# A change to a kernel

A Trainium2 kernel in raw Bass. Each change is traced through the code before it is run; then its result is given, and at the end why.

## The inputs

From the reference program:

~~~python
kernel_name = 'mk_prb_d1_jaxref_r4_0e6463'
~~~

The reference program's inputs, by name, type and shape:

~~~text
L0_attn_x: float32 [4, 2048, 256]
L0_attn_Wq: float32 [256, 256]
L0_attn_Wk: float32 [256, 256]
L0_attn_Wv: float32 [256, 256]
L0_attn_Wo: float32 [256, 256]
L0_ffn_w_gate: float32 [704, 256]
L0_ffn_w_up: float32 [704, 256]
L0_ffn_w_down: float32 [256, 704]
~~~

## The kernel

This version passes the check below. Parts that the changes do not touch are left out, as marked.

~~~python
from contextlib import ExitStack
import numpy as np
import concourse.bass as bass
from concourse import mybir
from concourse.bass import ds
ALU = mybir.AluOpType
ACT = mybir.ActivationFunctionType
F32 = mybir.dt.float32
I32 = mybir.dt.int32
BF16 = mybir.dt.bfloat16
AX = mybir.AxisListType
P = 128
BATCH, SEQ, DIM, HEADS, INNER = 4, 2048, 256, 16, 704
HEAD = DIM // HEADS
KT = DIM // P
GROUP = 512
GT = GROUP // P
TILES = BATCH * SEQ // P
GROUPS = BATCH * SEQ // GROUP
HG = 4
HGS = HEADS // HG
GU = 2 * INNER
IT = -(-INNER // P)
# ... lines 24 to 27 left out
PARTS = 3
TERMS = PARTS * (PARTS + 1) // 2
ROWS = TERMS * HEAD
ROWS_M = ROWS + PARTS
VW = 2 * HEAD
QB = SEQ // GROUP
KB = SEQ // P
# ... lines 35 to 44 left out
        self.eng, self.sem, self.base, self.n = eng, sem, 0, 0
# ... lines 46 to 53 left out
def await_on(sp, passed, sem, value):
    sp.wait_ge(sem, value)
    sp.sem_inc(passed, 1)
MAGIC = 2.0 ** 22
def fp4_scaled(nc, link, src, amax, nscale, inv, scaled, between=None):
    shape = [src.shape[0], src.shape[1] // FP4_BLOCK, FP4_BLOCK]
    blocks = src.rearrange("p (n b) -> p n b", b=FP4_BLOCK)
    link(nc.vector.tensor_reduce(amax, blocks, AX.X, ALU.max, apply_absolute_value=True))
    if between is not None:
        between()
    link(nc.vector.tensor_scalar(nscale, amax, -1.0 / 6.0, -1e-12, ALU.mult, ALU.min))
    link(nc.vector.reciprocal(inv, nscale))
    return nc.vector.scalar_tensor_tensor(out=scaled.rearrange("p (n b) -> p n b", b=FP4_BLOCK), in0=blocks,
                                          scalar=-FP4_DOWN, in1=inv.unsqueeze(2).broadcast_to(shape),
                                          op0=ALU.mult, op1=ALU.mult)
def fp4_rounded(nc, link, scaled, magic, nscale, out, between=None):
    shape = [out.shape[0], out.shape[1] // FP4_BLOCK, FP4_BLOCK]
    link(nc.vector.scalar_tensor_tensor(out=scaled, in0=magic, scalar=1.25 * MAGIC, in1=scaled,
                                        op0=ALU.max, op1=ALU.add))
    link(nc.vector.scalar_tensor_tensor(out=scaled, in0=magic, scalar=1.25 * MAGIC, in1=scaled,
                                        op0=ALU.max, op1=ALU.subtract))
    if between is not None:
        between()
    return nc.vector.tensor_tensor(out.rearrange("p (n b) -> p n b", b=FP4_BLOCK),
# ... lines 78 to 84 stand in the diff
        def sem(name):
            return ctx.enter_context(nc.semaphore(name))
        gu = ctx.enter_context(nc.psum_tensor("gu", [P, 2, 3 * 512], F32))
        misc = ctx.enter_context(nc.psum_tensor("misc", [P, 2, 512], F32))
        wqkvT = sb("wqkvT_sb", [P, KT, 3 * DIM])
        wguT = sb("wguT", [P, KT, GU])
        wdT = sb("wdT", [P, IT, DIM])
        stats = sb("stats", [P, TILES, 6])
        mean = sb("mean", [P, TILES])
        std = sb("std", [P, TILES])
        var = sb("var", [P, TILES])
        rstd = sb("rstd", [P, TILES])
        nmr = sb("nmr", [P, TILES])
        stats1 = sb("stats1", [P, GT, 6])
        mean1, var1, std1, square1, rstd1, nmr1 = (sb(name, [P, GT]) for name in
                                                   ("mean1", "var1", "std1", "square1", "rstd1", "nmr1"))
        xn = sb("xn", [P, GT, DIM])
        xq = sb("xq", [P, GT, DIM])
# ... lines 103 to 107 left out
        amax = sb("amax", [P, 6 * DIM // FP4_BLOCK])
        scale = sb("scale", [P, 6 * DIM // FP4_BLOCK])
        inv = sb("inv", [P, 6 * DIM // FP4_BLOCK])
# ... lines 111 to 116 left out
        parts = sb("parts", [P, PARTS, 4, GROUP], BF16)
        vt = sb("vt", [P, HGS, GT, HG, VW])
        wd_raw = sb("wd_raw", [P, KT, INNER])
        wgu_raw = parts[:].rearrange("p a b c -> p (a b c)").bitcast(F32)[:, 0:GU // P * DIM].rearrange(
            "p (r k) -> p r k", k=DIM)
# ... lines 122 to 142 left out
        pool_passed = sem("pool_passed1")
        xn_ready = sem("xn_ready")
        scaled_ready = sem("scaled_ready")
        magic_ready = sem("magic_ready")
        xq_ready = sem("xq_ready")
        bank_full = [sem("bank_full0"), sem("bank_full1")]
        bank_free = [sem("bank_free0"), sem("bank_free1")]
        gu_full = sem("gu_full")
        gu_free = sem("gu_free")
        silu_ready = sem("silu_ready")
        hq_ready = sem("hq_ready")
        turned_ready = sem("turned_ready")
        cs_loaded = sem("cs_loaded")
        rope_ready = sem("rope_ready")
        part1_ready = sem("part1_ready")
# ... lines 158 to 164 stand in the diff
        sp_passed = sem("sp_passed1")
        block = ctx.enter_context(nc.Block())
        GU_ROWS = slice(0, 5), slice(5, GU // P)
        HALF, HALVES = GT // 2, 2
        QUANTISED = GT + HALVES
        ahead = [("x", 0), ("x", 1)] + [("qk", f) for f in range(4)]
        lead = [(*job, 0) for job in ahead] + [("v", 0, 0), ("xq", 0, 0), ("xq", 1, 0)] + [("wd", i, 0) for i in (0, 2, 4, 5)]
        BEFORE_XQ = lead.index(("xq", 0, 0))
        def turned_hidden(t):
            return [("h0", t, 0), ("h1", t, 0)]
        def jobs(more):
            step = [("gu", 0, 0), ("v", 1, 0), ("gu", 1, 0), ("gu", 2, 0), *turned_hidden(0), ("gu", 3, 0), ("v", 2, 0),
                    ("down", 0, 0), ("v", 3, 0), *turned_hidden(1), ("h0", 2, 0), ("x", 0, 1), ("h1", 2, 0), ("x", 1, 1),
                    ("down", 1, 0), ("qk", 0, 1), ("qk", 1, 1), ("qk", 2, 1), ("down", 2, 0), ("h0", 3, 0),
                    ("xq", 0, 1), ("h1", 3, 0), ("qk", 3, 1), ("v", 0, 1), ("down", 3, 0), ("xq", 1, 1)]
# ... lines 180 to 209 left out
        def _(sp):
            xr = d["x"].rearrange("(t p) k -> p t k", p=P)
            wr = d["w_gu"].rearrange("(r p) k -> p r k", p=P)
            sp.dma_start(x_all[:, 0:GT, :], xr[:, 0:GT, :]).then_inc(x_first, 16)
# ... lines 214 to 216 left out
            def angles(g):
                sp.dma_start(cs[:, 0, :], d["cos"][:, ds(g * GROUP, GROUP)]).then_inc(cs_loaded, 16)
                sp.dma_start(cs[:, 1, :], d["sin"][:, ds(g * GROUP, GROUP)]).then_inc(cs_loaded, 16)
            def store_part(g, p):
                for f in range(4):
                    first = HEAD // 2 * (f % 2)
                    place = (PARTS - 1 - p if f // 2 else p) * HEAD + first
                    dst = d["qkp"][f // 2, :, ds(g, 1), place:place + HEAD // 2].rearrange(
                        "h g e a c -> h (g e a) c")
                    sp.dma_start(dst, parts[:, p, f, :]).then_inc(parts_stored, 16)
            def group(g, more):
                if more:
                    await_on(sp, sp_passed, turned_ready, g + 2)
                    angles(g + 1)
                await_on(sp, sp_passed, part1_ready, g + 1)
                store_part(g, 0)
                for t in range(1, GT):
                    wait_taken(sp, g, more, ("v", t, 0))
                    sp.sem_inc(sp_passed, 1)
                sp.dma_start(d["vscr"][:, ds(g, 1)].rearrange("h g p c -> p (h g) c"),
                             vt[:].rearrange("p h t a b -> p h (t a b)")).then_inc(v_stored, 16)
                await_on(sp, sp_passed, part2_ready, g + 1)
                store_part(g, 1)
                await_on(sp, sp_passed, part3_ready, g + 2)
                store_part(g, 2)
            angles(0)
            for g in range(1, GROUPS):
                sp.dma_start(x_all[:, g * GT:(g + 1) * GT, :], xr[:, g * GT:(g + 1) * GT, :]).then_inc(x_loaded, 16)
# ... lines 245 to 252 stand in the diff
        def _(pe):
            def turn_gate(k):
                for r in range(GU // P):
                    mm = nc.tensor.transpose(gu[:, k, r * P:(r + 1) * P], wgu_raw[:, r, k * P:(k + 1) * P], identf[:])
                mm.then_inc(w_turned, 1)
            def job(g, more, kind, t, ahead):
                group = ahead if g is None else g + ahead
                if kind == "gu":
                    if t >= HALF:
                        wait_taken(pe, g - 1, True, ("xq", 1, 1))
                    pe.wait_ge(gu_free, group * GT + t + 1)
                    for c0 in range(0, GU, 512):
                        w = min(512, GU - c0)
                        for k in range(KT):
# ... lines 267 to 285 left out
                if kind in ("x", "xq"):
                    for c in range(KT * HALF):
                        src = (xn if kind == "x" else xq)[:, t * HALF + c % HALF, (c // HALF) * P:(c // HALF + 1) * P]
                        mm = nc.tensor.transpose(bank[:, c * P:(c + 1) * P], src, identf[:])
# ... lines 290 to 293 left out
                elif kind == "v":
                    for k in range(KT):
                        mm = nc.tensor.matmul(bank[:, 0:DIM], xT[:, k, t * P:(t + 1) * P],
                                              wqkvT[:, k, 2 * DIM:3 * DIM], start=(k == 0), stop=(k == KT - 1))
                elif kind == "wd":
                    for i in down_blocks(t):
                        w = min(P, INNER - i * P)
                        for k in range(KT):
                            c = (i - t) * DIM + k * P
                            mm = nc.tensor.transpose(bank[0:w, c:c + P], wd_raw[:, k, i * P:i * P + w], identf[:])
                elif kind in ("h0", "h1"):
                    for i in range(4) if kind == "h0" else range(4, IT):
                        mm = nc.tensor.transpose(bank[:, (i % 4) * P:(i % 4 + 1) * P],
                                                 hq[:, t % 2, i * P:(i + 1) * P], identf[:])
                else:
                    for i in range(IT):
                        mm = nc.tensor.matmul(bank[:, 0:DIM], hT[:, t % 2, i, :], wdT[:, i, :],
# ... lines 311 to 323 left out
            with pe.Fori(0, GROUPS - 1) as g:
                for kind, t, ahead in jobs(True):
                    job(g, True, kind, t, ahead)
            for kind, t, ahead in jobs(False):
                job(GROUPS - 1, False, kind, t, ahead)
        @block.scalar
        def _(act):
            def norm(g, t, scales=rstd1, biases=nmr1):
                nc.scalar.activation(xn[:, t, :], x_all[:, ds(g * GT + t, 1), :].rearrange("p a b -> p (a b)"),
# ... lines 333 to 336 left out
            act.dma_start(identf[:], d["identf"]).then_inc(qkv_loaded, 16)
# ... lines 338 to 342 left out
            def weight_magnitude(n):
                piece, room, magic_room, _ = weights[n]
# ... lines 345 to 350 left out
            def take(g, more, kind, t, ahead):
# ... lines 352 to 354 left out
                if kind in ("x", "xq"):
                    k0 = 0 if kind == "x" else KT
                    dst = xT[:, k0:k0 + KT, t * HALF * P:(t + 1) * HALF * P]
                    src = bank.rearrange("p (k c) -> p k c", c=HALF * P)
                elif kind == "qk":
                    if t == 0:
                        act.wait_ge(rest_ready, group + 1)
                    dst, src = raw[:, t, :], bank
                elif kind == "v":
                    if t == 0:
                        act.wait_ge(v_stored, group * 16 + 1)
                    dst = vt[:, :, t, :, 0:HEAD]
                    src = bank[:, 0:DIM].rearrange("p (g h e) -> p g h e", g=HGS, h=HG)
                elif kind == "wd":
# ... lines 369 to 371 left out
                    src = bank[0:w, 0:n * DIM].rearrange("p (a b) -> p a b", a=n)
                elif kind == "h0":
                    dst, src = hT[:, t % 2, 0:4, :], bank.rearrange("p (k c) -> p k c", c=P)
                else:
                    dst = hT[:, t % 2, 4:IT, :]
                    src = bank[:, 0:(IT - 4) * P].rearrange("p (k c) -> p k c", c=P)
                nc.scalar.copy(dst, src).then_inc(bank_free[bank_use(g, more, (kind, t, ahead))[0]], 1)
            def magnitude(n, par, w):
                act.wait_ge(scaled_ready, n + 1)
                nc.scalar.activation(magic[:, par, 0:w], scaled[:, par, 0:w], ACT.Abs, scale=MAGIC).then_inc(magic_ready, 1)
            def group(g, more):
                def taken(kind, *tiles, ahead=0):
                    for t in tiles:
                        if more or not ahead:
                            take(g, more, kind, t, ahead)
                def norms(*tiles):
                    for u in tiles:
                        if more:
                            norm(g + 1, u)
                def gate(t):
                    act.wait_ge(gu_full, g * GT + t + 1)
                    nc.scalar.activation(silu[:, t % 2, :], gu[:, t % 2, 0:INNER], ACT.Silu).then_inc(silu_ready, 1)
                def magnitude_h(t):
                    magnitude(g * QUANTISED + HALVES + t, t % 2, INNER)
                def magnitude_x(half):
                    if more:
                        magnitude(g * QUANTISED + HALVES + GT + half, half, HALF * DIM)
                if more:
# ... lines 400 to 411 stand in the diff
                magnitude_h(1)
                act.wait_ge(rope_ready, g + 2)
                act.wait_ge(parts_stored, g * (PARTS * 4 * 16) + 1)
                nc.scalar.copy(parts[:, 0, :, :], raw[:]).then_inc(part1_ready, 1)
                gate(3)
                magnitude_h(2)
                taken("v", 2)
                norms(3)
                taken("v", 3)
                taken("h0", 1)
                taken("h1", 1)
                taken("h0", 2)
                taken("x", 0, ahead=1)
                taken("h1", 2)
                magnitude_h(3)
                taken("x", 1, ahead=1)
                taken("qk", 0, ahead=1)
                magnitude_x(0)
                taken("qk", 1, ahead=1)
                act.wait_ge(rest_ready, g + 2)
                nc.scalar.copy(parts[:, 1, :, :], turned[:]).then_inc(part2_ready, 1)
                taken("qk", 2, ahead=1)
                taken("h0", 3)
                taken("xq", 0, ahead=1)
                taken("h1", 3)
                magnitude_x(1)
                taken("qk", 3, ahead=1)
                taken("v", 0, ahead=1)
                taken("xq", 1, ahead=1)
# ... lines 441 to 449 left out
            magnitude(0, 0, HALF * DIM)
            take_gate(0)
            magnitude(1, 1, HALF * DIM)
# ... lines 453 to 456 left out
            with act.Fori(0, GROUPS - 1) as g:
                group(g, True)
            group(GROUPS - 1, False)
        @block.gpsimd
        def _(pool):
            nc.gpsimd.memset(vt[:], 1.0).then_inc(vt_set, 1)
            for s, n in ((bank_free[0], 1), (bank_free[1], 1), (gu_free, 2), (turned_ready, 1), (rope_ready, 1),
                         (rest_ready, 1), (part3_ready, 1), (parts_stored, 1), (v_stored, 1)):
                pool.sem_inc(s, n)
            POOL_LINKS = 11
            def variance_and_scale(j):
# ... lines 468 to 470 left out
                def linked(ins):
                    done[0] = done[0] + 1
                    ins.then_inc(pool_link, 1)
                    await_on(pool, pool_passed, pool_link, done[0])
                await_on(pool, pool_passed, next_stats, j + 1)
# ... lines 476 to 480 left out
                linked(nc.gpsimd.tensor_scalar(v, v, 1.0 / DIM, None, ALU.mult))
                linked(nc.gpsimd.tensor_scalar(m, m, -0.5, None, ALU.mult))
                nc.gpsimd.tensor_tensor(v, v, q, ALU.add).then_inc(next_var, 1)
                await_on(pool, pool_passed, next_recip, j + 1)
# ... lines 485 to 489 left out
                await_on(pool, pool_passed, next_ln, j + 1)
            with pool.Fori(0, GROUPS - 1) as j:
                variance_and_scale(j)
        @block.vector
        def _(dve):
            link = Chain(dve, dve_chain)
            nc.vector.memset(hq[:, :, INNER:IT * P], 0.0).then_inc(pads_set, 1)
            def scale_w(n):
                piece, room, _, scales = weights[n]
# ... lines 499 to 508 left out
            def statistics(tiles):
                for t in tiles:
                    last = nc.vector.bn_stats(stats[:, t, :], x_all[:, t, :])
                link(last)
            def next_statistics(g):
                for t in range(GT):
                    last = nc.vector.bn_stats(stats1[:, t, :],
                                              x_all[:, ds(g * GT + t, 1), :].rearrange("p a b -> p (a b)"))
                last.then_inc(next_stats, 1)
            def variances(tiles):
# ... lines 519 to 525 left out
                nc.vector.tensor_scalar(v, v, 1.0 / DIM, LN_EPS, ALU.mult, ALU.add)
# ... lines 527 to 538 left out
            def scaled_to(n, par, src, between=None):
                w = src.shape[1]
                b = w // FP4_BLOCK
                fp4_scaled(nc, link, src, amax[:, 0:b], nscale[:, par, 0:b], inv[:, 0:b],
                           scaled[:, par, 0:w], between).then_inc(scaled_ready, 1)
            def rounded_to(n, par, out, between=None):
                w = out.shape[1]
                dve.wait_ge(magic_ready, n + 1)
                return fp4_rounded(nc, link, scaled[:, par, 0:w], magic[:, par, 0:w],
                                   nscale[:, par, 0:w // FP4_BLOCK], out, between)
# ... lines 549 to 573 left out
            def second_rest(g):
                dve.wait_ge(part1_ready, g + 1)
                nc.vector.tensor_tensor(turned[:], raw[:], parts[:, 0, :, :], ALU.subtract).then_inc(rest_ready, 1)
            def third_part(g):
                dve.wait_ge(part2_ready, g + 1)
                nc.vector.tensor_tensor(parts[:, 2, :, :], turned[:], parts[:, 1, :, :],
# ... lines 580 to 591 left out
            def add_down(g, more, t):
                b, _ = bank_use(g, more, ("down", t, 0))
                wait_full(dve, g, more, ("down", t, 0))
                xt = x_all[:, ds(g * GT + t, 1), :].rearrange("p a b -> p (a b)")
                nc.vector.tensor_tensor(xt, misc[:, b, 0:DIM], xt, ALU.add).then_inc(bank_free[b], 1)
# ... lines 597 to 614 left out
            dve.wait_ge(x_loaded, (GROUPS - 1) * 16)
# ... lines 616 to 618 left out
            first = link.n
            per_group = FP4_LINKS * (GT + 2) + 1
            def group(g, more, further):
                link.enter(g * per_group + first)
# ... lines 623 to 653 left out
            with dve.Fori(0, GROUPS - 2) as g:
                group(g, True, True)
            group(GROUPS - 2, True, False)
            group(GROUPS - 1, False, False)
def attention_plan():
    tiles, n = [], 0
    for qb in range(QB):
        for j in range(GT):
            for c in range(qb):
                for h in range(HG):
# ... lines 664 to 666 left out
            for h in range(0, HG, heads):
# ... lines 668 to 674 left out
    all_cost, first, spent = sum(cost(e) for e in tiles), 0, 0
    while spent < LEAD * all_cost:
        spent += cost(tiles[first])
        first += 1
    events = [(*t, 0) for t in tiles[first:]] + [(*t, 1) for t in tiles[:first]]
    steps = [(qb, kb, kb - 4 * qb if kb >= 4 * qb else None) for qb in range(QB) for kb in range(4 * qb + 4)]
    scores = []
    for n, (qb, kb, j) in enumerate(steps):
        for h in range(HG):
            if h == WEIGH_AT and n and n % WEIGH_STEPS == 0:
                scores += [("weigh", m, *steps[m]) for m in range(n - WEIGH_STEPS, n)]
            scores.append(("scores", HG * n + h, n, qb, kb, j))
    scores += [("weigh", m, *steps[m]) for m in range(n + 1 - WEIGH_STEPS, n + 1)]
    plan, rows, outs, scored, at = [], [], 0, 0, 0
    for letter in ORDER:
# ... lines 690 to 697 left out
        else:
            plan.append(events[at])
            at += 1
            if at < len(events) and events[at][0] == "top":
                rows.append(("row", *events[at][1:]))
                plan.append(events[at])
                at += 1
    assert scored == len(scores) and at == len(events) and outs == QB and not rows
    for qb in range(QB):
        start = next(n for n, e in enumerate(plan) if e[0] == "scores" and e[3] == qb)
        assert all((n < start) == (not e[2]) for n, e in enumerate(plan) if e[0] == "row" and e[1] == qb)
    return plan, len(steps)
def ring_places(plan, more):
    uses = [e for e in plan if e[0] in ("tile", "row") and (more or not e[-1])]
# ... lines 712 to 717 left out
SUM_ROWS, SPLIT, LAST = QB * HEADS, (BATCH - 2) * QB, (BATCH - 1) * QB
def load_sums(sp, d, dst, b, loaded):
    for qb in range(QB):
        src = d["oscr"][:, b * QB + qb].rearrange("h (k r) c -> h k r c", r=VW)[:, :, HEAD, :]
        sp.dma_start(dst[qb * HEADS:(qb + 1) * HEADS, :], src).then_inc(loaded, 16)
# ... lines 723 to 725 left out
    return [flat[:, n:n + KT * GROUP].rearrange("p (k c) -> p k c", c=GROUP) for n in range(0, flat.shape[1], KT * GROUP)]
def load_turned(eng, d, dst, g, k, loaded):
    for h in range(HGS // KT):
        src = d["oscr"][k * HGS // KT + h, g].rearrange("(k r) c -> k r c", r=VW)[:, 0:HEAD, :]
        rows = slice(h * HG * HEAD, (h + 1) * HG * HEAD)
        eng.dma_start(dst[rows, k, :], src).then_inc(loaded, 16)
def load_recips(eng, d, recips, b, loaded):
    for p in range(PARTS):
        eng.dma_start(recips[p * HEADS:(p + 1) * HEADS], d["rscr"][p, b].rearrange("q h c -> h q c")
                      ).then_inc(loaded, 16)
def split_recips(pool, nc, links, base, rest, parts):
    nc.gpsimd.tensor_copy(parts[0], rest).then_inc(links, 1)
    pool.wait_ge(links, base + 1)
    nc.gpsimd.tensor_tensor(rest, rest, parts[0], ALU.subtract).then_inc(links, 1)
    pool.wait_ge(links, base + 2)
# ... lines 741 to 747 stand in the diff
    PROB_SLOTS = PROB_STEPS * HG
    ROW_COLS, ROW_LANDS = HG * PARTS * GT, HG * 16
    ahead_places = {e: n for n, e in enumerate(e for e in plan if e[0] in ("tile", "row") and e[-1])}
    places = {more: ring_places(plan, more) for more in (True, False)}
    AHEAD_USES, USES = len(ahead_places), len(places[True])
    assert USES % TILE_SLOTS == 0
    last_step = {e[2]: e[1] for e in plan if e[0] == "weigh"}
    block_tiles = {qb: [e[1] for e in plan if e[0] == "tile" and e[2] == qb] for qb in range(QB)}
    first_tile = {qb: min(n) for qb, n in block_tiles.items()}
    last_tile = {qb: next(e for e in plan if e[0] == "tile" and e[1] == max(n)) for qb, n in block_tiles.items()}
    def place(it, more, e):
        if it is None:
            return ahead_places[e], ahead_places[e] % TILE_SLOTS
        n = AHEAD_USES + places[more][e]
        return it * USES + n, n % TILE_SLOTS
    with ExitStack() as ctx:
        def sb(name, shape, dtype=F32):
            return ctx.enter_context(nc.sbuf_tensor(name, shape, dtype))
        def sem(name):
            return ctx.enter_context(nc.semaphore(name))
        score = ctx.enter_context(nc.psum_tensor("score", [P, SCORE_SLOTS, GROUP], F32))
        acc = ctx.enter_context(nc.psum_tensor("acc", [P, GROUP], F32))
        tile = ctx.enter_context(nc.psum_tensor("tile", [P, TILE_SLOTS, GROUP], F32))
        qs = [qs0, sb("qs1", [P, HG, SEQ], BF16)]
        ks = [ks0, sb("ks1", [P, HG, SEQ], BF16)]
        pick = sb("pick", [PARTS * HEADS, DIM])
        vs = [sb(f"vs{i}", [P, QB, GT, HG, VW]) for i in range(2)]
        prob = sb("prob", [P, PROB_SLOTS, GROUP])
        top = sb("top", [P, GT, HG, QB])
        topm = sb("topm", [P, GT * HG])
        rest = sb("rest", [P, GT * HG])
        top_parts = sb("top_parts", [P, QB, P], BF16)
        row = sb("row", [ROW_COLS, QB, P], BF16)
        acc_sb = sb("acc_sb", [P, 2, GROUP])
        sum_parts = sb("sum_parts", [SUM_ROWS, PARTS, BATCH - 1, GROUP], BF16)
        identb = sb("identb", [P, P], BF16)
        maskb = sb("maskb", [P, P], BF16)
        mask = sb("mask", [P, GROUP])
        mask_loaded = sem("mask_loaded")
        identb_ready = sem("identb_ready")
# ... lines 788 to 794 stand in the diff
        pv_done = sem("pv_done")
        acc_taken = sem("acc_taken")
        tile_full = sem("tile_full")
        tile_taken = sem("tile_taken")
        dve_passed = sem("dve_passed")
        row_landed = [sem(f"row_landed{c}") for c in range(QB)]
        topm_ready = sem("topm_ready")
        top_ready = sem("top_ready")
        pool_links = sem("pool_links")
        pool_passed = sem("pool_passed")
        out_stored = [sem("out_stored0"), sem("out_stored1")]
        pick_loaded = sem("pick_loaded")
        pick_ready = sem("pick_ready")
        ahead_loaded = sem("ahead_loaded")
        recips_loaded = sem("recips_loaded")
        sums_loaded = sem("sums_loaded")
        recips_ready = sem("recips_ready")
        recips_split = sem("recips_split")
        recips_stored = sem("recips_stored")
        sp_passed = sem("sp_passed2")
# ... lines 815 to 839 stand in the diff
                dst = d["oscr"].rearrange("h g p c -> (h g) p c")[ds(it * QB + qb, 1)]
                sp.dma_start(dst.rearrange("a p c -> (a p) c"), acc_sb[:, qb % 2, :]).then_inc(out_stored[qb % 2], 16)
            def place_row(it, par, more, e):
                n, _ = place(it, more, e)
                await_on(sp, sp_passed, tile_taken, n + 1 + TILE_SLOTS)
                qb = e[1]
                for h in range(HG):
                    sp.dma_start(qs[par][ROWS:ROWS_M, h, qb * GROUP:(qb + 1) * GROUP],
                                 row[h * PARTS * GT:(h + 1) * PARTS * GT, qb, :]).then_inc(row_landed[qb], 16)
            for n, e in enumerate(e for e in plan if e[0] == "row" and e[-1]):
                place_row(None, 0, None, e)
                for c in (2 * n, 2 * n + 1):
                    load_chunk(1, c)
            assert n == 1
            v_load(1, 1)
            def keep_recips():
                await_on(sp, sp_passed, pick_ready, 1)
                await_on(sp, sp_passed, recips_split, 1)
                for p in range(PARTS):
                    sp.dma_start(batch_recips(d, p, slice(0, BATCH - 1)), sum_parts[:, p, :, :]).then_inc(recips_stored, 16)
                await_on(sp, sp_passed, recips_stored, PARTS * 16)
                for b in range(BATCH - 2):
                    load_recips(sp, d, recips[:, b * QB:(b + 1) * QB, :], b, recips_loaded)
            def iteration(it, par, more):
                last = QB - 1
                for e in plan:
                    if e[0] == "row" and (more or not e[-1]):
                        place_row(it, (par + e[-1]) % 2, more, e)
                        if more is False and e[1] == last - 1:
                            for stored in out_stored:
                                await_on(sp, sp_passed, stored, it * (QB // 2 * 16) + 1)
                            await_on(sp, sp_passed, scores_ready, it * HEAD_STEPS)
                            for b in range(BATCH - 1):
                                load_sums(sp, d, sums[:, b, :], b, sums_loaded)
                    elif e[0] == "out":
                        if more is False and e[1] == last:
                            keep_recips()
                        store(it, e)
                        if more is False and e[1] == last - 1:
                            for g, dst in enumerate(ahead):
                                for k in range(KT):
                                    load_turned(sp, d, dst, g, k, ahead_loaded)
                    elif e[0] == "scores" and e[1] % HG == HG - 1 and more is True:
# ... lines 883 to 892 stand in the diff
            with loop(nc, sp, ITERS // 2 - 1) as i:
                iteration(i * 2, 0, True)
                iteration(i * 2 + 1, 1, True)
            iteration(ITERS - 2, 0, 1)
            iteration(ITERS - 1, 1, False)
            await_on(sp, sp_passed, ahead_loaded, len(ahead) * HGS * 16)
            await_on(sp, sp_passed, recips_loaded, (BATCH - 2) * PARTS * 16)
            await_on(sp, sp_passed, out_stored[0], ITERS * QB // 2 * 16 + 1)
            await_on(sp, sp_passed, out_stored[1], ITERS * QB // 2 * 16 + 1)
        @block.tensor
        def _(pe):
            def tile_slot(it, more, e):
                n, slot = place(it, more, e)
                pe.wait_ge(tile_taken, n + 1)
                return tile[:, slot, :]
            def max_tile(it, more, i, par, e):
                _, n, qb, j, c, h0, heads, width, _ = e
                if first_tile[qb] == n:
                    pe.wait_ge(q_loaded[par][qb], i * (PARTS * 16) + PARTS * 16)
                    pe.wait_ge(k_loaded[par][qb], i * (PARTS * 16) + PARTS * 16)
                bank = tile_slot(it, more, e)
                q0, k0 = (GT * qb + j) * P, c * GROUP
                for h in range(heads):
                    mm = nc.tensor.matmul(bank[:, h * width:(h + 1) * width],
                                          qs[par][0:ROWS, h0 + h, q0:q0 + P], ks[par][0:ROWS, h0 + h, k0:k0 + width],
                                          start=(h == 0), stop=True, skip_group_check=True)
                mm.then_inc(tile_full, 1)
            def max_row(it, more, at, e):
                if it is None:
                    pe.wait_ge(identb_ready, 2)
                pe.wait_ge(top_ready, at * QB + e[1] + 1)
# ... lines 924 to 926 left out
            def scores(it, par, e):
                _, k, n, qb, kb, j = e
                h = k % HG
                if kb == 0 and h == 0:
# ... lines 931 to 935 left out
                mm = nc.tensor.matmul(bank[:, 0:width], ks[par][0:ROWS_M, h, kb * P:(kb + 1) * P],
                                      qs[par][0:ROWS_M, h, qb * GROUP + off:(qb + 1) * GROUP],
# ... lines 938 to 942 left out
            def weigh(it, i, par, e):
                _, n, qb, kb, j = e
                if n == 0:
                    pe.wait_ge(v_loaded[par], i * 16 + 16)
                if kb == 0:
                    pe.wait_ge(acc_taken, it * QB + qb + 1)
                pe.wait_ge(probs_ready, it * HEAD_STEPS + HG * (n + 1) + SCORE_SLOTS)
                off = 0 if j is None else j * P
                for h in range(HG):
                    mm = nc.tensor.matmul(acc[h * VW:(h + 1) * VW, off:GROUP], vs[par][:, kb // GT, kb % GT, h, :],
                                          prob[:, (HG * n + h) % PROB_SLOTS, 0:GROUP - off],
                                          start=(kb == 0), stop=True, skip_group_check=True)
                mm.then_inc(pv_done, 1)
            for e in plan:
                if e[0] == "tile" and e[-1]:
                    max_tile(None, None, 0, 0, e)
                elif e[0] == "row" and e[-1]:
                    max_row(None, None, 0, e)
            def iteration(it, i, par, more):
                for e in plan:
                    if e[0] == "scores":
                        scores(it, par, e)
                    elif e[0] == "weigh":
                        weigh(it, i, par, e)
                    elif e[0] == "tile" and (more or not e[-1]):
                        max_tile(it, more, i + (par + e[-1]) // 2, (par + e[-1]) % 2, e)
                    elif e[0] == "row" and (more or not e[-1]):
# ... lines 970 to 978 left out
        def _(act):
            act.dma_start(mask[:], d["mask"]).then_inc(mask_loaded, 16)
            act.dma_start(pick[:], d["spread"]).then_inc(pick_loaded, 16)
            nc.scalar.copy(identb[:], identf[:]).then_inc(identb_ready, 1)
# ... lines 983 to 985 left out
            nc.scalar.copy(pickb[:], pick[:]).then_inc(pick_ready, 1)
            def exponentials(it, e):
                _, k, n, qb, kb, j = e
                width = GROUP if j is None else GROUP - j * P
                if k % HG == 0:
                    act.wait_ge(pv_done, it * STEPS + n + 1)
                act.wait_ge(scores_ready, it * HEAD_STEPS + k + 1)
                nc.scalar.activation(prob[:, k % PROB_SLOTS, 0:width], score[:, k % SCORE_SLOTS, 0:width],
                                     ACT.Exp, scale=HEAD ** -0.5).then_inc(probs_ready, 1)
            def take_acc(it, e):
                act.wait_ge(pv_done, it * STEPS + e[1] + 1 + PROB_STEPS)
                qb = e[2]
                act.wait_ge(out_stored[qb % 2], it * (QB // 2 * 16) + qb // 2 * 16 + 1)
# ... lines 999 to 1008 left out
        def _(pool):
# ... lines 1010 to 1012 left out
            for par in range(2):
                nc.gpsimd.memset(ks[par][ROWS:P, :, :].rearrange("p h c -> p (h c)").bitcast(F32), ONE_PAIR
# ... lines 1015 to 1017 left out
            def split_maxima(number, qb):
                part = top_parts[:, qb, 0:ROW_COLS].rearrange("q (h p j) -> q j h p", p=PARTS, j=GT)
                m, r = (a[:].rearrange("p (j h) -> p j h", h=HG) for a in (topm, rest))
                done = number * TOP_LINKS
                await_on(pool, pool_passed, topm_ready, number + 1)
                nc.gpsimd.tensor_copy(part[:, :, :, 0], m).then_inc(pool_links, 1)
                await_on(pool, pool_passed, pool_links, done + 1)
                nc.gpsimd.tensor_tensor(r, m, part[:, :, :, 0], ALU.subtract).then_inc(pool_links, 1)
                await_on(pool, pool_passed, pool_links, done + 2)
                nc.gpsimd.tensor_copy(part[:, :, :, 1], r).then_inc(pool_links, 1)
                await_on(pool, pool_passed, pool_links, done + 3)
                nc.gpsimd.tensor_tensor(part[:, :, :, 2], r, part[:, :, :, 1], ALU.subtract).then_inc(top_ready, 1)
            def iteration(it, more):
                for e in plan:
                    if e[0] == "top" and (more or not e[-1]):
                        split_maxima((it + e[2]) * QB + e[1], e[1])
# ... lines 1034 to 1040 left out
            split_recips(pool, nc, pool_links, ITERS * QB * TOP_LINKS, sums, [sum_parts[:, p] for p in range(PARTS)]
                         ).then_inc(recips_split, 1)
        @block.vector
        def _(dve):
# ... lines 1045 to 1050 left out
            def reduce_tile(it, more, e):
                _, _, qb, j, c, h0, heads, width, _ = e
# ... lines 1053 to 1063 left out
            def maxima(it, more, number, qb):
                n, _ = place(it, more, last_tile[qb])
# ... lines 1066 to 1071 left out
            def take_row(it, more, e):
                nc.vector.tensor_copy(row[:, e[1], :], tile_bank(it, more, e)[0:ROW_COLS, 0:P]).then_inc(tile_taken, 1)
            for e in plan:
# ... lines 1075 to 1078 left out
                elif e[0] == "row" and e[-1]:
                    take_row(None, None, e)
            def iteration(it, more):
                for e in plan:
                    if e[0] == "tile" and (more or not e[-1]):
                        reduce_tile(it, more, e)
                    elif e[0] == "top" and (more or not e[-1]):
                        maxima(it, more, (it + e[2]) * QB + e[1], e[1])
                    elif e[0] == "row" and (more or not e[-1]):
# ... lines 1088 to 1093 left out
            dve.wait_ge(sums_loaded, (BATCH - 1) * QB * 16)
            nc.vector.reciprocal(sums, sums).then_inc(recips_ready, 1)
def out_projection(nc, d, x_all, woT, ahead, pickb, recips, out):
    FIRST = len(ahead)
    Y_SLOTS = 4
    with ExitStack() as ctx:
        def sb(name, shape, dtype=F32):
            return ctx.enter_context(nc.sbuf_tensor(name, shape, dtype))
        def sem(name):
            return ctx.enter_context(nc.semaphore(name))
        spread = ctx.enter_context(nc.psum_tensor("o_spread", [P, 2, KT, GROUP], F32))
        prod = ctx.enter_context(nc.psum_tensor("o_prod", [P, GT, 512], F32))
        later = sb("later", [P, (GROUPS - FIRST) * KT * GROUP])
        attT = ahead + turned_groups(later[:])
        last_recips = sb("last_recips", [PARTS * HEADS, GROUPS - SPLIT, GROUP], BF16)
        scaledT = [sb(f"scaledT{i}", [P, KT, GROUP]) for i in range(2)]
        y = [sb(f"y{i}", [P, GT, DIM]) for i in range(Y_SLOTS)]
        sums = sb("last_sums", [SUM_ROWS, GROUP])
        sum_parts = sb("last_parts", [SUM_ROWS, PARTS, GROUP], BF16)
        att_loaded = [sem(f"att_loaded{g}") for g in range(FIRST, GROUPS)]
# ... lines 1114 to 1124 left out
        block = ctx.enter_context(nc.Block())
        @block.sync
        def _(sp):
            rows = out.rearrange("(g t p) k -> g p t k", t=GT, p=P)
            load_sums(sp, d, sums[:], BATCH - 1, sums_loaded)
            load_recips(sp, d, last_recips[:, 0:QB, :], BATCH - 2, recips_loaded[0])
            for g in range(GROUPS):
                if g == 6:
                    sp.wait_ge(recips_split, 1)
                    for p in range(PARTS):
                        sp.dma_start(batch_recips(d, p, slice(BATCH - 1, BATCH)).rearrange("p b c -> p (b c)"),
                                     sum_parts[:, p, :]).then_inc(recips_stored, 16)
                if g == 8:
                    sp.wait_ge(recips_stored, PARTS * 16)
                    load_recips(sp, d, last_recips[:, QB:2 * QB, :], BATCH - 1, recips_loaded[1])
                sp.wait_ge(prod_taken, (g + 1) * GT)
                sp.dma_start(rows[g], y[g % Y_SLOTS][:]).then_inc(y_stored[g % Y_SLOTS], 16)
            for stored in y_stored:
                sp.wait_ge(stored, GROUPS // Y_SLOTS * 16)
        @block.scalar
        def _(act):
            for g in range(FIRST, GROUPS):
# ... lines 1147 to 1149 left out
        def _(pe):
            def spread_recips(g):
                if g >= SPLIT:
                    pe.wait_ge(recips_loaded[(g - SPLIT) // QB], PARTS * 16)
                if g >= 2:
                    pe.wait_ge(scaled_ready, (g - 1) * KT)
                recip = recips[:, g, :] if g < SPLIT else last_recips[:, g - SPLIT, :]
                for k in range(KT):
                    nc.tensor.matmul(spread[:, g % 2, k, :], pickb[:, k * P:(k + 1) * P], recip,
                                     start=True, stop=True).then_inc(spread_full, 1)
            def project(g, t):
# ... lines 1161 to 1163 left out
                for k in range(KT):
                    mm = nc.tensor.matmul(prod[:, t, 0:DIM], scaledT[g % 2][:, k, t * P:(t + 1) * P], woT[:, k, :],
# ... lines 1166 to 1168 left out
            for g in range(GROUPS):
                if g + 1 < GROUPS:
# ... lines 1171 to 1174 left out
        def _(pool):
            pool.wait_ge(recips_ready, GT)
            split_recips(pool, nc, split_links, 0, sums[:], [sum_parts[:, p, :] for p in range(PARTS)]
                         ).then_inc(recips_split, 1)
        @block.vector
        def _(dve):
# ... lines 1181 to 1191 left out
            for g in range(GROUPS):
                if g >= Y_SLOTS:
                    dve.wait_ge(y_stored[g % Y_SLOTS], g // Y_SLOTS * 16)
                for t in range(GT):
                    dve.wait_ge(prod_full, g * GT + t + 1)
                    nc.vector.tensor_tensor(y[g % Y_SLOTS][:, t, :], prod[:, t, 0:DIM], x_all[:, g * GT + t, :],
                                            ALU.add).then_inc(prod_taken, 1)
                if g + 2 < GROUPS:
                    scale(g + 2)
                if g < GT:
                    if not g:
                        dve.wait_ge(sums_loaded, QB * 16)
                    piece = sums[:, g * P:(g + 1) * P]
                    nc.vector.reciprocal(piece, piece).then_inc(recips_ready, 1)
def program(nc, d, out):
    d["qkp"] = nc.dram_tensor("qkp", [2, HGS, GROUPS, PARTS * HEAD, HG, GROUP], BF16).ap()
    d["vscr"] = nc.dram_tensor("vscr", [HGS, GROUPS, P, GT * HG * VW], F32).ap()
# ... lines 1209 to 1224 stand in the diff
    inv_freq = (1.0 / np.float32(10000.0) ** (np.arange(half, dtype=np.float32) / np.float32(half))).astype(np.float32)
    angle = (np.arange(SEQ, dtype=np.float32)[:, None] * inv_freq[None, :]).astype(np.float32)
    freq = np.arange(P) % (HG * half) // HG
    cos = np.cos(angle).astype(np.float32).T[freq]
    sin = np.sin(angle).astype(np.float32).T[freq]
    row, col = np.indices((P, P))
    mask = np.concatenate([np.zeros((P, GROUP - P)), np.where(col <= row, 0.0, MASK)], axis=1).astype(np.float32)
    part_head = np.arange(PARTS * HEADS) % HEADS
    head_of = np.arange(DIM) // HEAD
    spread = (part_head[:, None] == head_of[None, :]).astype(np.float32)
    return {"spread": spread, "cos": np.tile(cos, (1, BATCH)), "sin": np.tile(sin, (1, BATCH)).astype(np.float32), "mask": mask,
            "identf": np.eye(P, dtype=np.float32)}
def halves(w):
    half = HEAD // 2
    return np.asarray(w).reshape(HGS, HG, 2, half, DIM).transpose(2, 0, 3, 1, 4).reshape(DIM, DIM).T
def kernel(L0_attn_x, L0_attn_Wq, L0_attn_Wk, L0_attn_Wv, L0_attn_Wo, L0_ffn_w_gate, L0_ffn_w_up, L0_ffn_w_down):
    from concourse import bacc
    from concourse.bass_utils import run_bass_kernel_spmd
    a = {
        "x": np.asarray(L0_attn_x).reshape(BATCH * SEQ, DIM),
        "wqkvT": np.concatenate([halves(L0_attn_Wq), halves(L0_attn_Wk), np.asarray(L0_attn_Wv).T], axis=1),
        "woT": np.asarray(L0_attn_Wo).T,
# ... lines 1247 to 1254 left out
    out = nc.dram_tensor("out", (BATCH * SEQ, DIM), F32, kind="ExternalOutput").ap()
    program(nc, d, out)
    r = run_bass_kernel_spmd(nc, [{f"in_{k}": v for k, v in a.items()}], core_ids=[0])
    return r.results[0]["out"].reshape(BATCH, SEQ, DIM)
~~~

## The check

Each version is built for the chip and then run in the instruction-level simulator with its race detector on. The run must end, and the outputs must be finite and agree with the reference within bounds. A version can fail by a data race, a semaphore race, a deadlock, NaN or inf, wrong values, a read of memory that it has not written, or a refusal by the build. The simulator fills memory that was never written with NaN and refuses most reads of bytes that still belong to an earlier tile.

## Change 1, to the kernel above

~~~diff
--- before.py
+++ after.py
@@ -78,7 +78,15 @@
                                    scaled.rearrange("p (n b) -> p n b", b=FP4_BLOCK),
                                    nscale.unsqueeze(2).broadcast_to(shape), ALU.mult)
 FP4_LINKS = 5
-def norm_ffn_qkv(nc, d, x_all, woT, identf):
+def load_stack(sp, d, buf, which, it, c, loaded):
+    src = d["qkp"][which].rearrange("h g e a c -> (h g) e a c")[ds(it * QB + c, 1)].rearrange("a e h c -> (a e) h c")
+    row = 0
+    for parts in range(PARTS, 0, -1):
+        first = (PARTS - parts) * HEAD if which else 0
+        sp.dma_start(buf[row:row + parts * HEAD, :, c * GROUP:(c + 1) * GROUP],
+                     src[first:first + parts * HEAD]).then_inc(loaded, 16)
+        row += parts * HEAD
+def norm_ffn_qkv(nc, d, x_all, woT, identf, ks0, k0_loaded, parts_stored):
     with ExitStack() as ctx:
         def sb(name, shape, dtype=F32):
             return ctx.enter_context(nc.sbuf_tensor(name, shape, dtype))
@@ -158,7 +166,6 @@
         rest_ready = sem("rest_ready")
         part2_ready = sem("part2_ready")
         part3_ready = sem("part3_ready")
-        parts_stored = sem("parts_stored")
         v_stored = sem("v_stored")
         vt_set = sem("vt_set")
         pads_set = sem("pads_set")
@@ -245,8 +252,10 @@
             sp.dma_start(woT[:], d["woT"].rearrange("(t p) n -> p t n", p=P)).then_inc(wo_loaded, 16)
             with sp.Fori(0, GROUPS - 1) as g:
                 group(g, True)
+            await_on(sp, sp_passed, parts_stored, (GROUPS - 1) * PARTS * 4 * 16 + 1)
+            for c in range(QB):
+                load_stack(sp, d, ks0, 1, 0, c, k0_loaded[c])
             group(GROUPS - 1, False)
-            await_on(sp, sp_passed, parts_stored, GROUPS * PARTS * 4 * 16 + 1)
             await_on(sp, sp_passed, v_stored, GROUPS * 16 + 1)
             await_on(sp, sp_passed, wo_loaded, 16)
         @block.tensor
@@ -400,12 +409,12 @@
                     act.wait_ge(next_var, g + 1)
                     nc.scalar.activation(std1[:], var1[:], ACT.Sqrt).then_inc(next_std, 1)
                 gate(0)
+                taken("v", 1)
+                magnitude_h(0)
+                gate(1)
                 if more:
                     act.wait_ge(next_ln, g + 1)
                 norms(0, 1, 2)
-                taken("v", 1)
-                magnitude_h(0)
-                gate(1)
                 gate(2)
                 taken("h0", 0)
                 taken("h1", 0)
@@ -741,7 +750,7 @@
     nc.gpsimd.tensor_copy(parts[1], rest).then_inc(links, 1)
     pool.wait_ge(links, base + 3)
     return nc.gpsimd.tensor_tensor(parts[2], rest, parts[1], ALU.subtract)
-def attention(nc, d, identf, qs0, ks0, ahead, sums, pickb, recips):
+def attention(nc, d, identf, qs0, ks0, k0_loaded, parts_stored, ahead, sums, pickb, recips):
     plan, STEPS = attention_plan()
     HEAD_STEPS = HG * STEPS
     SCORE_SLOTS, TILE_SLOTS, PROB_STEPS = 3, 4, 2 * WEIGH_STEPS
@@ -788,7 +797,7 @@
         maskb_ready = sem("maskb_ready")
         ones_ready = sem("ones_ready")
         q_loaded = [[sem(f"q_loaded{i}_{c}") for c in range(QB)] for i in range(2)]
-        k_loaded = [[sem(f"k_loaded{i}_{c}") for c in range(QB)] for i in range(2)]
+        k_loaded = [k0_loaded, [sem(f"k_loaded1_{c}") for c in range(QB)]]
         v_loaded = [sem("v_loaded0"), sem("v_loaded1")]
         scores_ready = sem("scores_ready")
         probs_ready = sem("probs_ready")
@@ -815,25 +824,17 @@
         block = ctx.enter_context(nc.Block())
         @block.sync
         def _(sp):
-            def stack(buf, which, it, c, loaded):
-                src = d["qkp"][which].rearrange("h g e a c -> (h g) e a c")[ds(it * QB + c, 1)].rearrange(
-                    "a e h c -> (a e) h c")
-                row = 0
-                for parts in range(PARTS, 0, -1):
-                    first = (PARTS - parts) * HEAD if which else 0
-                    sp.dma_start(buf[row:row + parts * HEAD, :, c * GROUP:(c + 1) * GROUP],
-                                 src[first:first + parts * HEAD]).then_inc(loaded, 16)
-                    row += parts * HEAD
             def v_load(par, it):
                 src = d["vscr"].rearrange("h g p c -> (h g) p c")[ds(it * QB, QB)]
                 sp.dma_start(vs[par][:].rearrange("p g t h e -> p g (t h e)"),
                              src.rearrange("g p c -> p g c")).then_inc(v_loaded[par], 16)
             def load_chunk(it, c):
-                stack(qs[it], 0, it, c, q_loaded[it][c])
-                stack(ks[it], 1, it, c, k_loaded[it][c])
+                load_stack(sp, d, qs[it], 0, it, c, q_loaded[it][c])
+                load_stack(sp, d, ks[it], 1, it, c, k_loaded[it][c])
             for c in range(QB):
-                load_chunk(0, c)
+                load_stack(sp, d, qs[0], 0, 0, c, q_loaded[0][c])
             v_load(0, 0)
+            await_on(sp, sp_passed, parts_stored, GROUPS * PARTS * 4 * 16 + 1)
             def store(it, e):
                 qb = e[1]
                 await_on(sp, sp_passed, acc_taken, it * QB + qb + 2)
@@ -883,10 +884,10 @@
                         n, qb, kb = e[2:5]
                         if n == last_step[qb]:
                             await_on(sp, sp_passed, scores_ready, it * HEAD_STEPS + HG * (n + 1))
-                            stack(qs[par], 0, it + 2, qb, q_loaded[par][qb])
+                            load_stack(sp, d, qs[par], 0, it + 2, qb, q_loaded[par][qb])
                         if qb == last and kb % GT == GT - 1:
                             await_on(sp, sp_passed, scores_ready, it * HEAD_STEPS + HG * (n + 1))
-                            stack(ks[par], 1, it + 2, kb // GT, k_loaded[par][kb // GT])
+                            load_stack(sp, d, ks[par], 1, it + 2, kb // GT, k_loaded[par][kb // GT])
                 if more is True:
                     await_on(sp, sp_passed, pv_done, it * STEPS + STEPS + PROB_STEPS)
                     v_load(par, it + 2)
@@ -1209,16 +1210,18 @@
     d["oscr"] = nc.dram_tensor("oscr", [HGS, GROUPS, P, GROUP], F32).ap()
     d["rscr"] = nc.dram_tensor("rscr", [PARTS, BATCH, QB, HEADS, GROUP], BF16).ap()
     with nc.sbuf_tensor("x_all", [P, TILES, DIM], F32) as x_all, nc.sbuf_tensor("woT_sb", [P, KT, DIM], F32) as woT, \
-            nc.sbuf_tensor("identf_sb", [P, P], F32) as identf:
-        norm_ffn_qkv(nc, d, x_all, woT, identf)
-        with nc.sbuf_tensor("qs0", [P, HG, SEQ], BF16) as qs0, nc.sbuf_tensor("ks0", [P, HG, SEQ], BF16) as ks0, \
-                nc.sbuf_tensor("pickb", [PARTS * HEADS, DIM], BF16) as pickb, \
+            nc.sbuf_tensor("identf_sb", [P, P], F32) as identf, nc.sbuf_tensor("ks0", [P, HG, SEQ], BF16) as ks0, \
+            ExitStack() as signals:
+        k0_loaded = [signals.enter_context(nc.semaphore(f"k_loaded0_{c}")) for c in range(QB)]
+        parts_stored = signals.enter_context(nc.semaphore("parts_stored"))
+        norm_ffn_qkv(nc, d, x_all, woT, identf, ks0, k0_loaded, parts_stored)
+        with nc.sbuf_tensor("qs0", [P, HG, SEQ], BF16) as qs0, nc.sbuf_tensor("pickb", [PARTS * HEADS, DIM], BF16) as pickb, \
                 nc.sbuf_tensor("recips", [PARTS * HEADS, SPLIT, GROUP], BF16) as recips:
             q_flat, k_flat = (buf[:].rearrange("p h c -> p (h c)").bitcast(F32) for buf in (qs0, ks0))
             half = k_flat.shape[1] // 2
             ahead = turned_groups(q_flat) + turned_groups(k_flat[:, 0:half])
             sums = k_flat[0:SUM_ROWS, half:half + (BATCH - 1) * GROUP].rearrange("p (b c) -> p b c", c=GROUP)
-            attention(nc, d, identf, qs0, ks0, ahead, sums, pickb, recips)
+            attention(nc, d, identf, qs0, ks0, k0_loaded, parts_stored, ahead, sums, pickb, recips)
             out_projection(nc, d, x_all, woT, ahead, pickb, recips, out)
 def constants():
     half = HEAD // 2
~~~

### Trace

1. The diff, in order.
- `stack` becomes the module-level `load_stack`; `norm_ffn_qkv` gains `ks0, k0_loaded, parts_stored`.
- `parts_stored` is no longer made inside norm.
- Norm's sync engine waits for `(GROUPS - 1) * PARTS * 4 * 16 + 1` and loads four chunks of `ks0` before `group(GROUPS - 1, False)`. The final `parts_stored` wait leaves that block.
- ScalarE: `taken("v", 1)`, `magnitude_h(0)` and `gate(1)` move ahead of `next_ln` and `norms(0, 1, 2)`.
- Attention: new parameters; `k_loaded[0]` is `k0_loaded`; only q chunks are loaded at the start, then v, then the full `parts_stored` wait. Later loads are renamed.
- `program`: `ks0` and five semaphores are allocated before norm.

2. `load_stack` keeps the old body, with `sp` and `d` passed. For K, `parts` = 3, 2, 1 gives `first` = 0, 16, 32 and rows 0:48, 48:80, 80:96. Three DMAs of 16 give 48 per chunk, the `PARTS * 16` that `max_tile` awaits. All 96 = `ROWS` partitions are written. Every call has the new argument list.

3. Is the source in DRAM complete? GROUPS = 16. The pool adds 1, and each group issues 3*4 stores of 16 = 192. After the loop over g = 0..14 the count can reach 15*192 + 1 = 2881. The wait asks for 2881 and group 15's stores are not yet issued, so every store of groups 0..14 has landed. With `it` = 0, index c = 0..3 of `(h g)` means head group 0, groups 0..3. Group 15 writes only g = 15. The reads are ordered and disjoint from later stores.

4. Can that wait hang? The stores it needs were issued by the same queue earlier, and they wait on nothing after issue. ScalarE's `act.wait_ge(parts_stored, g * (PARTS * 4 * 16) + 1)` at g = 15 also needs 2881. No cycle arises.

5. `ks0` as a destination. Its tensor is live from before norm, so no norm buffer shares its bytes. The pool later memsets `ks[par][ROWS:P]`, partitions 96..127, disjoint from 0:96. `max_tile` waits `k_loaded[0][qb]` at 48. The later load for it = 2 takes the count to 96 after the `scores_ready` wait of it = 0, as before. The semaphore is not made anew in attention, so its 48 survives.

6. q chunks for it = 0 read groups 0..3 as well. The same engine passed 2881 earlier, so their stores have landed. v is covered by the remaining `v_stored` wait. Chunks of it = 1 read groups 4..7 and follow the full wait. The full value is 16*192 + 1 = 3073, exactly reachable.

7. The moved final wait also protected SBUF. Group 15's stores read `parts` and may still run when attention begins. Which attention writes precede 3073, and could they hit `parts`?
Attention's layout in bytes per partition, in allocation order: x_all, woT, identf, ks0 end at 84480; qs0 100864; pickb 101376; recips 109568; qs1 125952; ks1 142336; pick 143360; vs 159744; then `prob`.
`WEIGH_STEPS` is not printed. With 2, `prob` has 16 slots of 2048 and ends at 192512. The rest (top 256, topm and rest 128, top_parts 1024, row 1024, acc_sb 4096, sum_parts 9216, identb and maskb 512, mask 2048) ends at 210816, below about 208 KiB.

8. Where `parts` lies. Printed norm buffers before it: weights 23552, statistics 3008, xn and xq 8192, and amax, scale, inv about 1152 (block 16). Unprinted ones inferred from use: xT 8192, hT 6144, hq 6144, silu 5632, scaled and magic 11264, raw and turned 16384, cs 4096, nscale about 352. The start is near 178600 and the end near 190900, inside `prob`. The exact addresses rest on lines left out.

9. Is `prob` written before 3073? `exponentials` needs scores, whose operand rows 96:99 come from `place_row`, which the sync engine issues after its wait for 3073. The row wait inside `scores` is in left-out lines, but a `row_landed` semaphore per query block exists for it. With it, the first `prob` write is ordered through sync wait, row DMA, PE and ScalarE. Before that wait, the writes are q into qs0, v into vs0, pick, pickb, mask, maskb and identb, the pool memsets of ks0 and ks1, and DVE and pool writes to top, topm, rest, top_parts and row. The first group lies below 159744 or above 208256. The second starts at 192512, above the estimated end by roughly 1.6 KB. An additional unseen buffer of a few KiB before `parts` would make these overlap, and then it would be a race. The printed lines do not show one.

10. Would an extra hidden-product buffer be needed? `magnitude_h(0)` waits for `scaled_ready` before `gate(2)` rewrites silu slot 0, and `magnitude_h(1)` precedes `gate(3)`. An in-place product in `silu` is therefore consistent with the order, both before and after the change.

11. ScalarE reorder. `gate(0)`, `v1`, `magnitude_h(0)`, `gate(1)` now run before the wait for `next_ln`. The std activation that the pool and DVE chain needs still comes earlier. The moved work waits on PE and DVE for the current group; the norms produce only xn for g + 1, whose first PE use is `("x", 0, 1)`, after `("h0", 2, 0)`. Bank order v1, h0, h1 is unchanged. In the last group the norms do nothing. xn of the current group was consumed for the ahead jobs in the previous trip, and running the norms later only gives readers more time. No circular wait appears.

12. Space in norm grows by 16384. The estimate: start of `parts` 178600 + 12288 + vt 8192 + wd_raw 5632 is about 204700, under about 212,800 by some 8 KB. The total cannot be formed exactly.

13. Weighing. The early K load, counts and reorder close. The riskiest new access is group 15's store reading `parts` while attention reuses its bytes. For `prob` it is closed by `await_on(sp, sp_passed, parts_stored, GROUPS * PARTS * 4 * 16 + 1)` standing before the first `place_row`. The small early buffers are kept apart only by address. A pass is the forecast, with a data race as the main alternative.

Verdict before the run: it passes the check (chance of passing: 70 in 100).

### Result

The version read memory that it had not written, or went out of bounds.

~~~text
RuntimeError: Attempt to read data for sbuf tensor parts (id: 42) accessed memory that's potentially conflicting with
  - top_parts (line 774, 
~~~

## Trying a fix

The message, cut after "line 774, ", says a read of norm's `parts` met bytes of attention's `top_parts`. The removed end-of-norm wait for 3073 lets group 15's `store_part` DMAs outlive norm. Attention's sync engine still waits, but Pool and VectorE do not, so they can write `top_parts`, and likewise `top`, `topm`, `rest` and `row`, before the first `place_row`. Step 9's gap of 1.6 KB was an estimate. Let S be the end of `prob`: `top_parts` occupies S+384 to S+1408, so the 12288 bytes of `parts` lie between S-11904 and S+13696. The repair must keep early writes out of that range. Allocating `prob` after `row` does so and keeps the overlap of stores and loads; waits in Pool would have to precede left-out lines.

~~~diff
--- before.py
+++ after.py
@@ -782,5 +782,4 @@
         pick = sb("pick", [PARTS * HEADS, DIM])
         vs = [sb(f"vs{i}", [P, QB, GT, HG, VW]) for i in range(2)]
-        prob = sb("prob", [P, PROB_SLOTS, GROUP])
         top = sb("top", [P, GT, HG, QB])
         topm = sb("topm", [P, GT * HG])
@@ -788,4 +787,5 @@
         top_parts = sb("top_parts", [P, QB, P], BF16)
         row = sb("row", [ROW_COLS, QB, P], BF16)
+        prob = sb("prob", [P, PROB_SLOTS, GROUP])
         acc_sb = sb("acc_sb", [P, 2, GROUP])
         sum_parts = sb("sum_parts", [SUM_ROWS, PARTS, BATCH - 1, GROUP], BF16)
~~~

`prob` takes at least 16384 bytes, so the five small buffers now end by S-13952, below `parts`. `prob`, `acc_sb` and `sum_parts` then cover S+2432 up to S+15744, past its highest possible end. Their writers follow the first row DMA, which stands behind the 3073 wait. `identb` and `mask` keep their places, and the space total is unchanged. The remaining risks are in-order allocation and the left-out row wait in `scores`, which probably exists. Chance of passing: 80 in 100.

The patched version passed the check.

The run confirms that moving `prob` behind `row` clears the fault; it was not run on a chip. The patch cures by placement, adds no wait and gives up nothing of the change, but safety now rests on allocation order and a guessed row wait in `scores`. "cover S+2432 up to S+15744" is false: `prob` ends at S+2432, and the three start at S-13952 or lower, depending on the unprinted size of `prob`. Waits for 3073 in Pool and VectorE are another place.

## Why change 1 failed

Freed bytes may be reused only by a write ordered after the last read of the old tensor. The simulator refused a read of `parts` because its bytes conflicted with the later tensor `top_parts`. Before the change, norm's own wait for 3073 gave that order.

On a chip, harm needs a write into those bytes before a store has read them. VectorE's memset of `top_parts[:, :, ROW_COLS:P]` at the start of attention, in a line left out, waits for nothing.

The trace in hindsight. Step 7 asked the right question, but steps 8 and 9 answered it with an address estimate. Step 9 said of the small buffers that they start at 192512, "above the estimated end by roughly 1.6 KB", and step 13 kept them "apart only by address". The estimate inferred the number and the sizes of unseen buffers and guessed `WEIGH_STEPS`; the message shows that `parts` and `top_parts` overlap.

No estimate was needed to see the danger. Step 9 itself placed the `top_parts` writes before the 3073 wait, and it relied only on distance for them. Its argument that closes `prob` through `place_row` agrees with the patched version, which passes with `prob`, `acc_sb` and `sum_parts` allocated over the whole range where `parts` can lie.

Step 10 argued that no extra hidden-product buffer was needed, which could only support the same estimate. The counts 2881 and 3073 and the early K load hold.

To carry over. When a wait for DMA stores moves past the end of the scope that owns their SBUF source, check that every write of a later tensor is ordered after the stores have read those bytes, or provably lands elsewhere, and do not let estimated addresses stand in for it.
